# Last-unit tail reworked: gram-row stores of the final round split over the SP and Activation queues, tensor and scalar order of the last unit rearranged, gather pacing table retuned

A Trainium2 kernel in raw Bass, reviewed for correctness before it was run.

## The reference

~~~python
import numpy as np
import jax
import jax.numpy as jnp
def _softmax(x, axis=-1):
    return jax.nn.softmax(x, axis=axis)
def _gelu(x):
    return jax.nn.gelu(x, approximate=True)
def _silu(x):
    return jax.nn.silu(x)
def _sigmoid(x):
    return jax.nn.sigmoid(x)
def _layernorm(x, axis=-1, eps=1e-05):
    m = jnp.mean(x, axis=axis, keepdims=True)
    v = jnp.var(x, axis=axis, keepdims=True)
    return (x - m) / jnp.sqrt(v + eps)
def _scatter_add(tgt, idx, src, axis=0):
    return tgt.at[idx].add(src)
def _segment_sum(src, seg, n):
    return jax.ops.segment_sum(src, seg, n)
kernel_name = 'mk_dlrm_tower_d1_rec_r8_87a5d5'
def setup_inputs(seed: int=0):
    np.random.seed(seed)
    _w = jnp.asarray
    def _rec_inputs():
        import jax
        import jax.numpy as jnp
        _tk = jax.random.key(seed)
        dense_ctx = jax.random.normal(jax.random.fold_in(_tk, 190), (2048, 16), jnp.float32)
        ids = jnp.stack([jax.random.randint(jax.random.fold_in(_tk, 200 + f), (2048,), 0, v, jnp.int32) for f, v in enumerate([1250, 1250, 1250, 12500, 125000, 1250, 125000, 1000, 1000, 1000, 125000, 1000, 1000, 1250, 1250, 1000, 1250, 1000, 1000, 12500, 1000, 1250, 1000, 1250, 1000, 1000, 12500, 1000, 1000, 1250, 1250, 1250])], axis=1)
        tbl_0 = 0.05 * jax.random.normal(jax.random.fold_in(_tk, 500 + 0), (1250, 64), jnp.float32)
        tbl_1 = 0.05 * jax.random.normal(jax.random.fold_in(_tk, 500 + 1), (1250, 64), jnp.float32)
        tbl_2 = 0.05 * jax.random.normal(jax.random.fold_in(_tk, 500 + 2), (1250, 64), jnp.float32)
        tbl_3 = 0.05 * jax.random.normal(jax.random.fold_in(_tk, 500 + 3), (12500, 64), jnp.float32)
        tbl_4 = 0.05 * jax.random.normal(jax.random.fold_in(_tk, 500 + 4), (125000, 64), jnp.float32)
        tbl_5 = 0.05 * jax.random.normal(jax.random.fold_in(_tk, 500 + 5), (1250, 64), jnp.float32)
        tbl_6 = 0.05 * jax.random.normal(jax.random.fold_in(_tk, 500 + 6), (125000, 64), jnp.float32)
        tbl_7 = 0.05 * jax.random.normal(jax.random.fold_in(_tk, 500 + 7), (1000, 64), jnp.float32)
        tbl_8 = 0.05 * jax.random.normal(jax.random.fold_in(_tk, 500 + 8), (1000, 64), jnp.float32)
        tbl_9 = 0.05 * jax.random.normal(jax.random.fold_in(_tk, 500 + 9), (1000, 64), jnp.float32)
        tbl_10 = 0.05 * jax.random.normal(jax.random.fold_in(_tk, 500 + 10), (125000, 64), jnp.float32)
        tbl_11 = 0.05 * jax.random.normal(jax.random.fold_in(_tk, 500 + 11), (1000, 64), jnp.float32)
        tbl_12 = 0.05 * jax.random.normal(jax.random.fold_in(_tk, 500 + 12), (1000, 64), jnp.float32)
        tbl_13 = 0.05 * jax.random.normal(jax.random.fold_in(_tk, 500 + 13), (1250, 64), jnp.float32)
        tbl_14 = 0.05 * jax.random.normal(jax.random.fold_in(_tk, 500 + 14), (1250, 64), jnp.float32)
        tbl_15 = 0.05 * jax.random.normal(jax.random.fold_in(_tk, 500 + 15), (1000, 64), jnp.float32)
        tbl_16 = 0.05 * jax.random.normal(jax.random.fold_in(_tk, 500 + 16), (1250, 64), jnp.float32)
        tbl_17 = 0.05 * jax.random.normal(jax.random.fold_in(_tk, 500 + 17), (1000, 64), jnp.float32)
        tbl_18 = 0.05 * jax.random.normal(jax.random.fold_in(_tk, 500 + 18), (1000, 64), jnp.float32)
        tbl_19 = 0.05 * jax.random.normal(jax.random.fold_in(_tk, 500 + 19), (12500, 64), jnp.float32)
        tbl_20 = 0.05 * jax.random.normal(jax.random.fold_in(_tk, 500 + 20), (1000, 64), jnp.float32)
        tbl_21 = 0.05 * jax.random.normal(jax.random.fold_in(_tk, 500 + 21), (1250, 64), jnp.float32)
        tbl_22 = 0.05 * jax.random.normal(jax.random.fold_in(_tk, 500 + 22), (1000, 64), jnp.float32)
        tbl_23 = 0.05 * jax.random.normal(jax.random.fold_in(_tk, 500 + 23), (1250, 64), jnp.float32)
        tbl_24 = 0.05 * jax.random.normal(jax.random.fold_in(_tk, 500 + 24), (1000, 64), jnp.float32)
        tbl_25 = 0.05 * jax.random.normal(jax.random.fold_in(_tk, 500 + 25), (1000, 64), jnp.float32)
        tbl_26 = 0.05 * jax.random.normal(jax.random.fold_in(_tk, 500 + 26), (12500, 64), jnp.float32)
        tbl_27 = 0.05 * jax.random.normal(jax.random.fold_in(_tk, 500 + 27), (1000, 64), jnp.float32)
        tbl_28 = 0.05 * jax.random.normal(jax.random.fold_in(_tk, 500 + 28), (1000, 64), jnp.float32)
        tbl_29 = 0.05 * jax.random.normal(jax.random.fold_in(_tk, 500 + 29), (1250, 64), jnp.float32)
        tbl_30 = 0.05 * jax.random.normal(jax.random.fold_in(_tk, 500 + 30), (1250, 64), jnp.float32)
        tbl_31 = 0.05 * jax.random.normal(jax.random.fold_in(_tk, 500 + 31), (1250, 64), jnp.float32)
        _rk = jax.random.fold_in(_tk, 7)
        W_top1 = 0.0441942 * jax.random.normal(jax.random.fold_in(_tk, 801), (512, 512), jnp.float32)
        W_top2 = 0.0441942 * jax.random.normal(jax.random.fold_in(_tk, 802), (512, 256), jnp.float32)
        W_top3 = 0.0625 * jax.random.normal(jax.random.fold_in(_tk, 803), (256, 1), jnp.float32)
        b_top1 = jnp.zeros((512,), jnp.float32)
        b_top2 = jnp.zeros((256,), jnp.float32)
        return (dense_ctx, ids, tbl_0, tbl_1, tbl_2, tbl_3, tbl_4, tbl_5, tbl_6, tbl_7, tbl_8, tbl_9, tbl_10, tbl_11, tbl_12, tbl_13, tbl_14, tbl_15, tbl_16, tbl_17, tbl_18, tbl_19, tbl_20, tbl_21, tbl_22, tbl_23, tbl_24, tbl_25, tbl_26, tbl_27, tbl_28, tbl_29, tbl_30, tbl_31, W_top1, b_top1, W_top2, b_top2, W_top3)
    dense_ctx, ids, tbl_0, tbl_1, tbl_2, tbl_3, tbl_4, tbl_5, tbl_6, tbl_7, tbl_8, tbl_9, tbl_10, tbl_11, tbl_12, tbl_13, tbl_14, tbl_15, tbl_16, tbl_17, tbl_18, tbl_19, tbl_20, tbl_21, tbl_22, tbl_23, tbl_24, tbl_25, tbl_26, tbl_27, tbl_28, tbl_29, tbl_30, tbl_31, W_top1, b_top1, W_top2, b_top2, W_top3 = _rec_inputs()
    def _L0_rec_setup():
        import jax, jax.numpy as jnp
        import numpy as np
        NUM_FIELDS = 32
        key = jax.random.key(seed)
        x = jax.random.normal(key, (2048, NUM_FIELDS, 64), dtype=jnp.float32)
        return {'x': x}
    _L0_rec_all = _L0_rec_setup()
    _L0_rec_in = {k: v for k, v in _L0_rec_all.items() if k in ()}
    del _L0_rec_all
    return {'dense_ctx': dense_ctx, 'ids': ids, 'tbl_0': tbl_0, 'tbl_1': tbl_1, 'tbl_2': tbl_2, 'tbl_3': tbl_3, 'tbl_4': tbl_4, 'tbl_5': tbl_5, 'tbl_6': tbl_6, 'tbl_7': tbl_7, 'tbl_8': tbl_8, 'tbl_9': tbl_9, 'tbl_10': tbl_10, 'tbl_11': tbl_11, 'tbl_12': tbl_12, 'tbl_13': tbl_13, 'tbl_14': tbl_14, 'tbl_15': tbl_15, 'tbl_16': tbl_16, 'tbl_17': tbl_17, 'tbl_18': tbl_18, 'tbl_19': tbl_19, 'tbl_20': tbl_20, 'tbl_21': tbl_21, 'tbl_22': tbl_22, 'tbl_23': tbl_23, 'tbl_24': tbl_24, 'tbl_25': tbl_25, 'tbl_26': tbl_26, 'tbl_27': tbl_27, 'tbl_28': tbl_28, 'tbl_29': tbl_29, 'tbl_30': tbl_30, 'tbl_31': tbl_31, 'W_top1': W_top1, 'b_top1': b_top1, 'W_top2': W_top2, 'b_top2': b_top2, 'W_top3': W_top3}
def reference(dense_ctx, ids, tbl_0, tbl_1, tbl_2, tbl_3, tbl_4, tbl_5, tbl_6, tbl_7, tbl_8, tbl_9, tbl_10, tbl_11, tbl_12, tbl_13, tbl_14, tbl_15, tbl_16, tbl_17, tbl_18, tbl_19, tbl_20, tbl_21, tbl_22, tbl_23, tbl_24, tbl_25, tbl_26, tbl_27, tbl_28, tbl_29, tbl_30, tbl_31, W_top1, b_top1, W_top2, b_top2, W_top3):
    import jax
    import jax.numpy as jnp
    def _L0_rec_ref(x):
        import jax, jax.numpy as jnp
        import numpy as np
        NUM_FIELDS = 32
        n = x.shape[1]
        gram = jnp.einsum('bnd,bmd->bnm', x, x)
        rows, cols = jnp.triu_indices(n, k=1)
        inner_product = gram[:, rows, cols][..., None]
        return inner_product
    e = jnp.stack([tbl_0[ids[:, 0]], tbl_1[ids[:, 1]], tbl_2[ids[:, 2]], tbl_3[ids[:, 3]], tbl_4[ids[:, 4]], tbl_5[ids[:, 5]], tbl_6[ids[:, 6]], tbl_7[ids[:, 7]], tbl_8[ids[:, 8]], tbl_9[ids[:, 9]], tbl_10[ids[:, 10]], tbl_11[ids[:, 11]], tbl_12[ids[:, 12]], tbl_13[ids[:, 13]], tbl_14[ids[:, 14]], tbl_15[ids[:, 15]], tbl_16[ids[:, 16]], tbl_17[ids[:, 17]], tbl_18[ids[:, 18]], tbl_19[ids[:, 19]], tbl_20[ids[:, 20]], tbl_21[ids[:, 21]], tbl_22[ids[:, 22]], tbl_23[ids[:, 23]], tbl_24[ids[:, 24]], tbl_25[ids[:, 25]], tbl_26[ids[:, 26]], tbl_27[ids[:, 27]], tbl_28[ids[:, 28]], tbl_29[ids[:, 29]], tbl_30[ids[:, 30]], tbl_31[ids[:, 31]]], axis=1)
    z = _L0_rec_ref(e)
    z = z.reshape(z.shape[0], -1)
    h = jnp.concatenate([z, dense_ctx], axis=1)
    h = jnp.maximum(h @ W_top1 + b_top1, 0.0)
    h = jnp.maximum(h @ W_top2 + b_top2, 0.0)
    y = h @ W_top3
    return y
_drawn_inputs = setup_inputs
def setup_inputs(seed=0):
    import zlib
    import numpy as np
    out = dict(_drawn_inputs(seed))
    spreads = {'b_top1': (0.0, 0.1), 'b_top2': (0.0, 0.1)}
    factors = {}
    for name, (base, spread) in spreads.items():
        noise = np.random.default_rng([zlib.crc32(name.encode()), seed]).standard_normal(out[name].shape)
        drawn = base * np.exp(spread * noise) if base else spread * noise
        out[name] = jnp.asarray(drawn.astype(out[name].dtype))
    for name, factor in factors.items():
        out[name] = (out[name] * factor).astype(out[name].dtype)
    return out
~~~

## The kernel before

This version passed the check below.

~~~python
import itertools
from contextlib import ExitStack
import concourse.bass as bass
from concourse import mybir
F32 = mybir.dt.float32
F16 = mybir.dt.float16
BF16 = mybir.dt.bfloat16
I32 = mybir.dt.int32
ALU = mybir.AluOpType
ACT = mybir.ActivationFunctionType
BATCH, FIELDS, DIM, CTX = 2048, 32, 64, 16
P = 128
UNIT = 512
UNITS = BATCH // UNIT
HALF = UNIT // 2
ROUNDS = 2
KROWS = 125
PARTS = 3
SELECTED = [7, 8, 9, 11, 12, 15, 17, 18, 20, 22, 24, 25, 27, 28, 16, 21, 23, 29, 30, 31]
GATHERED = [f for f in range(FIELDS) if f not in SELECTED]
ORDER = GATHERED + SELECTED
N_SEL, N_GAT = len(SELECTED), len(GATHERED)
GROUPS = [range(k, min(k + 4, N_GAT)) for k in range(0, N_GAT, 4)]
N_PAIRS, N_TURNS = N_SEL // 2, len(GROUPS)
RING = 4
WIDE = 2
STAGE_SLOTS = 4
Q = 4
H1, H2 = 512, 256
J1, J2 = H1 // P, H2 // P
G_PITCH = 64
HALF_I = 8
CHUNKS = 4
LAST = UNITS - 1
PASSES = [(u, 0, UNIT) for u in range(LAST)] + [(LAST, HALF * r, HALF) for r in range(ROUNDS)]
MOVES = 3 * Q
NEAR_SPACERS, SPACERS = 1, 3
NEAR_SPACED = range(48, 62)
BEHIND = {48: (0, 0, 0), 50: (0, 0, 1), 52: (0, 0, 2), 54: (0, 0, 3),
          56: (0, 1, 0), 58: (0, 1, 1), 60: (0, 1, 2), 62: (0, 1, 3),
          90: (1, 0, 0), 92: (1, 0, 1), 94: (1, 0, 2), 96: (1, 0, 3),
          102: (1, 1, 0), 103: (1, 1, 1), 105: (1, 1, 2), 106: (1, 1, 3),
          139: (2, 0, 0), 141: (2, 0, 1), 143: (2, 0, 2), 145: (2, 0, 3),
          151: (2, 1, 0), 152: (2, 1, 1), 154: (2, 1, 2), 155: (2, 1, 3),
          189: (3, 0, 0), 190: (3, 0, 1), 191: (3, 0, 2)}
def sel_no(u, g):
    return N_PAIRS * u + g
def gat_no(u, r, x):
    return N_TURNS * (ROUNDS * u + r) + x
def emptied_no(u, r, b):
    return 2 * (ROUNDS * u + r) + b
def piece_no(u, g, half, at):
    return 4 * (N_PAIRS * u + g) + 2 * half + at
def pair_row(n, m):
    n, m = min(n, m), max(n, m)
    return n * (2 * FIELDS - 1 - n) // 2 + m - n - 1
def dlrm_tower_kernel(nc, chunks, ctx_t, ids_gat, ids_sel, tables, packed, w1, b1, w2, b2, w3, out):
    first_chunk = [sum(chunks[:k]) for k in range(N_SEL)]
    halves = [((0, c // 2), (c // 2, c)) for c in chunks]
    half_most = max(b - a for h in halves for a, b in h)
    pair_chunks = [(first_chunk[2 * g], chunks[2 * g] + chunks[2 * g + 1]) for g in range(N_PAIRS)]
    pair_most = max(k for _, k in pair_chunks)
    assert all(chunks[2 * g] == chunks[2 * g + 1] for g in range(N_PAIRS))
    with ExitStack() as ctx:
        def sb(name, shape, dt):
            return ctx.enter_context(nc.sbuf_tensor(name, shape, dt))
        def psum(name, shape, dt):
            return ctx.enter_context(nc.psum_tensor(name, shape, dt))
        def sem(name):
            return ctx.enter_context(nc.semaphore(name))
        ident = sb("ident", [P, P], F32)
        row_ids = {c: sb(f"row_ids{c}", [P, c], F32) for c in sorted(set(chunks))}
        gat_ids = sb("gat_ids", [P, UNITS * ROUNDS * 2 * N_GAT], I32)
        sel_ids = sb("sel_ids", [P, N_SEL * BATCH // P], I32)
        sel_f16 = sb("sel_f16", [P, N_SEL * BATCH // P], F16)
        ids_wide = sb("ids_wide", [P, N_SEL, UNIT], F16)
        tabs = sb("tabs", [P, sum(chunks), PARTS, DIM], BF16)
        onehot = sb("onehot", [P, RING, half_most, UNIT], BF16)
        rows = sb("rows", [P, ROUNDS, N_GAT, 2, DIM], F32)
        vecs = sb("vecs", [P, HALF, FIELDS], F32)
        work = sb("work", [P, FIELDS * P + Q * UNIT], F32)
        gram_sb = work[:, 0:FIELDS * P].rearrange("p (m x) -> p m x", m=FIELDS)
        z = work[:, FIELDS * P:].rearrange("p (c x) -> p c x", c=Q)
        gram_rows = gram_sb.rearrange("p m (r h i) -> p r h m i", r=ROUNDS, h=2)
        stage = [work[:, pair_most * DIM * t:pair_most * DIM * (t + 1)].rearrange("p (k d) -> p k d", d=DIM)
                 for t in range(STAGE_SLOTS)]
        w1_sb = sb("w1_sb", [P, Q, H1], F32)
        w2_sb = sb("w2_sb", [P, J1, H2], F32)
        w3_sb = sb("w3_sb", [P, J2], F32)
        b1_sb = sb("b1_sb", [P, J1], F32)
        b2_sb = sb("b2_sb", [P, J2], F32)
        h1 = sb("h1", [P, J1, UNIT], F32)
        h2 = sb("h2", [P, J2, UNIT], F32)
        spare = sb("spare", [P, 1], F32)
        y = [sb(f"y{b}", [1, UNIT], F32) for b in range(2)]
        sel_ps = psum("sel_ps", [P, 2, 512], F32)
        gat_ps = psum("gat_ps", [P, 2, 512], F32)
        gram_ps = psum("gram_ps", [P, 2, 16, FIELDS], F32)
        tower_ps = psum("tower_ps", [P, 2, UNIT], F32)
        ids_scratch = nc.dram_tensor("ids_scratch", (UNITS, N_SEL, UNIT), F16, kind="Internal").ap()
        products = [nc.dram_tensor(f"products{u}", ((FIELDS + 1) * G_PITCH, UNIT), F32, kind="Internal").ap()
                    for u in range(UNITS)]
        gat_ids_in = [sem(f"gat_ids_in{i}") for i in range(2)]
        sel_ids_in = sem("sel_ids_in")
        sel_f16_ready = sem("sel_f16_ready")
        scratch_out = sem("scratch_out")
        wide_in = [sem(f"wide_in{w}") for w in range(N_SEL // WIDE)]
        stage_in = [sem(f"stage_in{t}") for t in range(STAGE_SLOTS)]
        w_in = sem("w_in")
        ident_zero = sem("ident_zero")
        ident_ready = sem("ident_ready")
        row_ids_ready = sem("row_ids_ready")
        hi_ready = sem("hi_ready")
        rest_ready = sem("rest_ready")
        mid_ready = sem("mid_ready")
        tabs_ready = sem("tabs_ready")
        onehot_ready = sem("onehot_ready")
        onehot_used = sem("onehot_used")
        spaced = sem("spaced")
        rows_in = [[sem(f"rows_in{r}_{x}") for x in range(N_TURNS)] for r in range(ROUNDS)]
        sel_emptied = sem("sel_emptied")
        gat_full = sem("gat_full")
        gat_emptied = sem("gat_emptied")
        gram_half = sem("gram_half")
        gram_full = sem("gram_full")
        gram_emptied = sem("gram_emptied")
        products_out = sem("products_out")
        z_in = [sem(f"z_in{b}") for b in range(2)]
        h1_full = sem("h1_full")
        h1_ready = sem("h1_ready")
        h2_full = sem("h2_full")
        h2_ready = sem("h2_ready")
        y_full = sem("y_full")
        y_ready = sem("y_ready")
        y_out = [sem(f"y_out{b}") for b in range(2)]
        def sel_bank(u, g):
            if u == 1 and g in (2, 3):
                return tower_ps[:, g - 2, :]
            if u == 1 and g in (4, 5):
                return gat_ps[:, g - 4, :]
            return sel_ps[:, sel_no(u, g) % 2, :]
        block = ctx.enter_context(nc.Block())
        @block.sync
        def _(sp):
            def load_stage(g):
                c0, k = pair_chunks[g]
                if g >= STAGE_SLOTS:
                    sp.wait_ge(tabs_ready, g - STAGE_SLOTS + 1)
                sp.dma_start(stage[g % STAGE_SLOTS][:, 0:k, :], packed[:, c0:c0 + k, :])\
                  .then_inc(stage_in[g % STAGE_SLOTS], 16)
            def load_wide(u, w):
                if u > 0:
                    sp.wait_ge(onehot_ready, piece_no(u - 1, w, 1, 1) + 1)
                sp.dma_start(ids_wide[:, WIDE * w:WIDE * w + WIDE, :],
                             ids_scratch[u, WIDE * w:WIDE * w + WIDE, :].partition_broadcast(P))\
                  .then_inc(wide_in[w], 16)
            def rows_out(u, s, of, to):
                g = products[u][0:FIELDS * G_PITCH, :].rearrange("(n t) x -> n t x", t=G_PITCH)
                half = FIELDS // 2
                low, high = slice(32 * s, 32 * s + half), slice(32 * s + half, 32 * s + 32)
                sp.dma_start(g[0:half, 1:FIELDS, to], gram_sb[low, 1:FIELDS, of]).then_inc(products_out, 16)
                sp.dma_start(g[half:, half + 1:FIELDS, to], gram_sb[high, half + 1:FIELDS, of])\
                  .then_inc(products_out, 16)
                sp.dma_start(g[half:, FIELDS:FIELDS + half - 1, to], gram_sb[high, 0:half - 1, of])\
                  .then_inc(products_out, 16)
            def rows_back(v):
                u, x0, width = PASSES[v]
                at = slice(x0, x0 + width)
                if v > 0:
                    sp.wait_ge(h1_full, J1 * min(v, LAST))
                sp.dma_start(z[P - CTX:P, Q - 1, at], ctx_t[:, UNIT * u + x0:UNIT * u + x0 + width]).then_inc(z_in[v % 2], 16)
                sp.wait_ge(products_out, 16 * MOVES * (v + 1))
                for q in range(Q):
                    diagonals = products[u][q + 1:q + 1 + FIELDS * (G_PITCH + 1), at]\
                        .rearrange("(n t) x -> n t x", t=G_PITCH + 1)[:, 0:4 * Q:4, :]
                    if q < Q - 1:
                        sp.dma_start(z[32 * q:32 * q + 32, :, at], diagonals).then_inc(z_in[v % 2], 16)
                    else:
                        half = FIELDS // 2
                        sp.dma_start(z[32 * q:32 * q + 32, 0:Q - 1, at], diagonals[:, 0:Q - 1, :]).then_inc(z_in[v % 2], 16)
                        sp.dma_start(z[32 * q:32 * q + half, Q - 1, at], diagonals[0:half, Q - 1, :]).then_inc(z_in[v % 2], 16)
            def store(v):
                u, x0, width = PASSES[v]
                sp.wait_ge(y_ready, v + 1)
                sp.dma_start(out[UNIT * u + x0:UNIT * u + x0 + width, :].rearrange("s a -> a s"), y[v % 2][:, 0:width])\
                  .then_inc(y_out[v % 2], 16)
            first = ROUNDS * 2 * N_GAT
            sp.dma_start(gat_ids[:, 0:first], ids_gat[:, 0:first]).then_inc(gat_ids_in[0], 16)
            sp.wait_ge(sel_f16_ready, 1)
            sp.dma_start(ids_scratch.rearrange("u k x -> (u k x)").rearrange("(p x) -> p x", p=P), sel_f16[:])\
              .then_inc(scratch_out, 16)
            sp.wait_ge(scratch_out, 16)
            load_wide(0, 0)
            load_stage(2)
            load_wide(0, 1)
            load_stage(3)
            sp.dma_start(gat_ids[:, first:], ids_gat[:, first:]).then_inc(gat_ids_in[1], 16)
            for w in range(2, N_SEL // WIDE):
                load_wide(0, w)
            for g in range(STAGE_SLOTS, N_PAIRS):
                load_stage(g)
            sp.dma_start(w1_sb[:], w1).then_inc(w_in, 16)
            sp.dma_start(w2_sb[:], w2).then_inc(w_in, 16)
            sp.dma_start(b1_sb[:], b1).then_inc(w_in, 16)
            sp.dma_start(b2_sb[:], b2).then_inc(w_in, 16)
            sp.dma_start(w3_sb[:], w3).then_inc(w_in, 16)
            for u in range(LAST):
                for w in range(N_PAIRS):
                    load_wide(u + 1, w)
                sp.wait_ge(gram_emptied, 2 * emptied_no(u + 1, 0, 0))
                for s in range(Q):
                    rows_out(u, s, slice(0, P), slice(P * s, P * s + P))
                rows_back(u)
                if u > 0:
                    store(u - 1)
            for r in range(ROUNDS):
                if r == 0:
                    sp.wait_ge(gram_emptied, 2 * emptied_no(LAST, 1, 0))
                else:
                    sp.wait_ge(gram_emptied, 2 * emptied_no(LAST + 1, 0, 0))
                for s in range(Q):
                    rows_out(LAST, s, slice(64 * r, 64 * r + 64), slice(HALF * r + 64 * s, HALF * r + 64 * s + 64))
                rows_back(LAST + r)
            store(LAST - 1)
            store(LAST)
            store(LAST + 1)
            sp.wait_ge(y_out[0], 16 * 3)
            sp.wait_ge(y_out[1], 16 * 2)
        @block.gpsimd
        def _(pool):
            nc.gpsimd.memset(ident[:], 0.0).then_inc(ident_zero, 1)
            for c, t in row_ids.items():
                nc.gpsimd.iota(t[:], pattern=[[1, c]], base=0, channel_multiplier=c,
                               allow_small_or_imprecise_dtypes=True).then_inc(row_ids_ready, 1)
            pool.wait_ge(ident_zero, 1)
            nc.gpsimd.affine_select(out=ident[:], in_=ident[:], compare_op=ALU.not_equal, fill=1.0, base=0,
                                    pattern=[[-1, P]], channel_multiplier=1).then_inc(ident_ready, 1)
            count = itertools.count()
            def spacer():
                n = next(count)
                if n > 0:
                    pool.wait_ge(spaced, n)
                nc.gpsimd.memset(spare[:], 0.0).then_inc(spaced, 1)
            def gather(u, r, x, k, h):
                at = ((u * ROUNDS + r) * 2 + h) * N_GAT + k
                nc.gpsimd.indirect_dma_start(
                    out=rows[:, r, k, h, :], out_offset=None, in_=tables[GATHERED[k]],
                    in_offset=bass.IndirectOffsetOnAxis(ap=gat_ids[:, at:at + 1], axis=0)).then_inc(rows_in[r][x], 16)
            def chunk_done(u, r, c):
                pool.wait_ge(gram_full if c % 2 == 1 else gram_half, emptied_no(u, r, c // 2) + 1)
            for u in range(UNITS):
                if u < 2:
                    pool.wait_ge(gat_ids_in[u], 16)
                of_unit = [(r, x, k, h) for r in range(ROUNDS) for x in range(N_TURNS) for k in GROUPS[x] for h in range(2)]
                for n, (r, x, k, h) in enumerate(of_unit):
                    if u > 0 and k == GROUPS[x].start and h == 0:
                        pool.wait_ge(gat_full, gat_no(u - 1, r, x) + 1)
                    if len(of_unit) * u + n in BEHIND:
                        chunk_done(*BEHIND[len(of_unit) * u + n])
                    gather(u, r, x, k, h)
                    for _ in range(NEAR_SPACERS if len(of_unit) * u + n in NEAR_SPACED else SPACERS):
                        spacer()
        @block.scalar
        def _(act):
            def high(g):
                act.wait_ge(stage_in[g % STAGE_SLOTS], 16 * (g // STAGE_SLOTS + 1))
                c0, k = pair_chunks[g]
                nc.scalar.copy(tabs[:, c0:c0 + k, 0, :], stage[g % STAGE_SLOTS][:, 0:k, :]).then_inc(hi_ready, 1)
            def middle(g):
                act.wait_ge(rest_ready, g + 1)
                c0, k = pair_chunks[g]
                nc.scalar.copy(tabs[:, c0:c0 + k, 1, :], stage[g % STAGE_SLOTS][:, 0:k, :]).then_inc(mid_ready, 1)
            def selected(u, g):
                act.wait_ge(onehot_used, piece_no(u, g, 1, 1) + 1)
                for at in range(2):
                    for h in range(2):
                        last = nc.scalar.copy(vecs[DIM * h:DIM * h + DIM, :, N_GAT + 2 * g + at],
                                              sel_bank(u, g)[DIM * at:DIM * at + DIM, HALF * h:HALF * h + HALF])
                last.then_inc(sel_emptied, 1)
            def gathered(u, r, x):
                n = gat_no(u, r, x)
                act.wait_ge(gat_full, n + 1)
                at, fields = GROUPS[x].start, len(GROUPS[x])
                nc.scalar.copy(vecs[:, P * r:P * r + P, at:at + fields],
                               gat_ps[:, n % 2, 0:P * fields].rearrange("p (f j) -> p j f", f=fields))\
                  .then_inc(gat_emptied, 1)
            def gram(u, r, b, halves):
                if r == 0 and b == 0 and u > 0:
                    act.wait_ge(products_out, 16 * MOVES * u)
                act.wait_ge(gram_full, emptied_no(u, r, b) + 1)
                for h in halves:
                    nc.scalar.copy(gram_rows[:, r, h, :, 16 * b:16 * b + 16],
                                   gram_ps[:, h, :, :].rearrange("p i m -> p m i")).then_inc(gram_emptied, 1)
            def layer1(v, j):
                width = PASSES[v][2]
                act.wait_ge(h1_full, J1 * v + j + 1)
                nc.scalar.activation(h1[:, j, 0:width], tower_ps[:, (v + j) % 2, 0:width], ACT.Relu,
                                     bias=b1_sb[:, j:j + 1]).then_inc(h1_ready, 1)
            def layer2(v, outs=range(J2)):
                width = PASSES[v][2]
                for o in outs:
                    act.wait_ge(h2_full, J2 * v + o + 1)
                    nc.scalar.activation(h2[:, o, 0:width], tower_ps[:, (v + o) % 2, 0:width], ACT.Relu,
                                         bias=b2_sb[:, o:o + 1]).then_inc(h2_ready, 1)
            def layer3(v):
                width = PASSES[v][2]
                act.wait_ge(y_full, v + 1)
                if v > 1:
                    act.wait_ge(y_out[v % 2], 16 * (v // 2))
                nc.scalar.copy(y[v % 2][:, 0:width], tower_ps[0:1, v % 2, 0:width]).then_inc(y_ready, 1)
            act.dma_start(sel_ids[:], ids_sel).then_inc(sel_ids_in, 16)
            for g in range(2):
                act.dma_start(stage[g][:, 0:pair_chunks[g][1], :],
                              packed[:, pair_chunks[g][0]:pair_chunks[g][0] + pair_chunks[g][1], :])\
                   .then_inc(stage_in[g], 16)
            high(0)
            middle(0)
            high(1)
            high(2)
            middle(1)
            high(3)
            middle(2)
            middle(3)
            for g in range(2):
                selected(0, g)
                high(g + 4)
                middle(g + 4)
            for u in range(UNITS):
                for g in range(2, N_PAIRS):
                    selected(u, g)
                    if g == 2 and u > 1:
                        layer3(u - 2)
                    if u == 0 and g + 4 < N_PAIRS:
                        high(g + 4)
                        middle(g + 4)
                    if g >= N_PAIRS - N_TURNS:
                        gathered(u, 0, g - N_PAIRS + N_TURNS)
                if u == 0:
                    act.wait_ge(w_in, 16 * 5)
                else:
                    layer1(u - 1, 0)
                    layer1(u - 1, 1)
                gram(u, 0, 0, (0, 1))
                if u > 0:
                    layer1(u - 1, 2)
                    layer1(u - 1, 3)
                if u == 0:
                    for x in range(N_TURNS):
                        gathered(u, 1, x)
                gram(u, 0, 1, (0, 1))
                if u > 0:
                    for x in range(N_TURNS):
                        gathered(u, 1, x)
                if u == LAST:
                    layer2(u - 1, (0,))
                gram(u, 1, 0, (0, 1) if u < LAST else (0,))
                if u == LAST:
                    layer2(u - 1, (1,))
                    layer3(u - 1)
                    gram(u, 1, 1, (0,))
                else:
                    if u > 0:
                        layer2(u - 1, (0,))
                    act.wait_ge(gram_full, emptied_no(u, 1, 1) + 1)
                    selected(u + 1, 0)
                    if u > 0:
                        layer2(u - 1, (1,))
                    selected(u + 1, 1)
            for v in (LAST, LAST + 1):
                for j in range(J1):
                    layer1(v, j)
                layer2(v)
                layer3(v)
        @block.vector
        def _(dve):
            dve.wait_ge(sel_ids_in, 16)
            nc.vector.tensor_copy(sel_f16[:], sel_ids[:]).then_inc(sel_f16_ready, 1)
            dve.wait_ge(row_ids_ready, len(row_ids))
            def rest(g):
                dve.wait_ge(hi_ready, g + 1)
                c0, k = pair_chunks[g]
                piece = stage[g % STAGE_SLOTS][:, 0:k, :]
                nc.vector.tensor_tensor(piece, piece, tabs[:, c0:c0 + k, 0, :], ALU.subtract).then_inc(rest_ready, 1)
            def low(g):
                dve.wait_ge(mid_ready, g + 1)
                c0, k = pair_chunks[g]
                nc.vector.tensor_tensor(tabs[:, c0:c0 + k, 2, :], stage[g % STAGE_SLOTS][:, 0:k, :],
                                        tabs[:, c0:c0 + k, 1, :], ALU.subtract).then_inc(tabs_ready, 1)
            def one_hots(u, g, half):
                if half == 0:
                    dve.wait_ge(wide_in[g], 16 * (u + 1))
                for at in range(2):
                    k, n = 2 * g + at, piece_no(u, g, half, at)
                    if n >= RING:
                        dve.wait_ge(onehot_used, n - RING + 1)
                    c0, c1 = halves[k][half]
                    for c in range(c0, c1):
                        last = nc.vector.tensor_scalar(onehot[:, n % RING, c - c0, :], ids_wide[:, k, :],
                                                       row_ids[chunks[k]][:, c:c + 1], None, ALU.is_equal)
                    last.then_inc(onehot_ready, 1)
            def gram(u, r, b, halves):
                dve.wait_ge(gram_full, emptied_no(u, r, b) + 1)
                for h in halves:
                    nc.vector.tensor_copy(gram_rows[:, r, h, :, 16 * b:16 * b + 16],
                                          gram_ps[:, h, :, :].rearrange("p i m -> p m i")).then_inc(gram_emptied, 1)
            rest(0)
            low(0)
            one_hots(0, 0, 0)
            rest(1)
            one_hots(0, 0, 1)
            low(1)
            rest(2)
            for g in range(1, N_PAIRS):
                one_hots(0, g, 0)
                if g + 1 < N_PAIRS:
                    low(g + 1)
                one_hots(0, g, 1)
                if g + 2 < N_PAIRS:
                    rest(g + 2)
            for u in range(1, UNITS):
                for g in range(N_PAIRS):
                    one_hots(u, g, 0)
                    if u == 1 and g == 5:
                        gram(0, 1, 1, (0, 1))
                    one_hots(u, g, 1)
                    if u > 1 and g == 2:
                        gram(u - 1, 1, 1, (0, 1))
            for b in range(2):
                gram(LAST, 1, b, (1,))
        @block.tensor
        def _(pe):
            def select(u, g, parts=(0, 1)):
                n = sel_no(u, g)
                if u == 1 and g in (4, 5) and parts[0] == 0:
                    pe.wait_ge(gat_emptied, gat_no(0, 1, N_TURNS - 1) + 1)
                elif u == 1 and g in (6, 7) and parts[0] == 0:
                    pe.wait_ge(sel_emptied, n - 5)
                elif n >= 2 and parts[0] == 0 and not (u == 1 and g in (2, 3)):
                    pe.wait_ge(sel_emptied, n - 1)
                if u == 0:
                    pe.wait_ge(tabs_ready, g + 1)
                last = [None, None]
                for half in parts:
                    pe.wait_ge(onehot_ready, piece_no(u, g, half, 1) + 1)
                    c0, c1 = halves[2 * g][half]
                    for c in range(c0, c1):
                        for part in range(PARTS):
                            for at in range(2):
                                k = 2 * g + at
                                last[at] = nc.tensor.matmul(
                                    sel_bank(u, g)[DIM * at:DIM * at + DIM, :], tabs[:, first_chunk[k] + c, part, :],
                                    onehot[:, piece_no(u, g, half, at) % RING, c - c0, :],
                                    start=(c == 0 and part == 0), stop=(c == chunks[k] - 1 and part == PARTS - 1),
                                    skip_group_check=True)
                    for at in range(2):
                        last[at].then_inc(onehot_used, 1)
            def turn(u, r, x):
                n = gat_no(u, r, x)
                if u == 1 and r == 0 and x < 2:
                    pe.wait_ge(sel_emptied, sel_no(1, 5 if n % 2 == 1 else 4) + 1)
                elif n >= 2:
                    pe.wait_ge(gat_emptied, n - 1)
                pe.wait_ge(rows_in[r][x], 16 * 2 * len(GROUPS[x]) * (u + 1))
                for at, k in enumerate(GROUPS[x]):
                    last = nc.tensor.transpose(gat_ps[:, n % 2, P * at:P * at + P],
                                               rows[:, r, k, :, :].rearrange("p h d -> p (h d)"), ident[:])
                last.then_inc(gat_full, 1)
            def gram(u, r, c):
                b = c // 2
                if c == 0:
                    pe.wait_ge(sel_emptied, N_PAIRS * (u + 1))
                    pe.wait_ge(gat_emptied, gat_no(u, r, N_TURNS - 1) + 1)
                if c % 2 == 0 and emptied_no(u, r, b) > 0:
                    pe.wait_ge(gram_emptied, 2 * emptied_no(u, r, b))
                for i in range(HALF_I * (c % 2), HALF_I * (c % 2) + HALF_I):
                    for h in range(2):
                        for s in range(Q):
                            v = vecs[DIM * h:DIM * h + DIM, P * r + 32 * s + 16 * b + i, :]
                            last = nc.tensor.matmul(gram_ps[32 * s:32 * s + 32, h, i, :], v, v, start=True, stop=True,
                                                    skip_group_check=True)
                last.then_inc(gram_full if c % 2 == 1 else gram_half, 1)
            def layer1(v, j, parts=(0, 1)):
                u, x0, width = PASSES[v]
                if parts[0] == 0:
                    if j == 0:
                        pe.wait_ge(z_in[v % 2], 16 * 6 * (v // 2 + 1))
                    if j == 1 and v > 0:
                        pe.wait_ge(y_ready, v)
                    if j >= 2:
                        pe.wait_ge(h1_ready, J1 * v + j - 1)
                for c in range(2 * parts[0], 2 * parts[-1] + 2):
                    last = nc.tensor.matmul(tower_ps[:, (v + j) % 2, 0:width], w1_sb[:, c, P * j:P * j + P],
                                            z[:, c, x0:x0 + width], start=(c == 0), stop=(c == Q - 1), skip_group_check=True)
                if parts[-1] == 1:
                    last.then_inc(h1_full, 1)
            def layer2(v, o, inner=range(J1)):
                width = PASSES[v][2]
                for j in inner:
                    if o == 0:
                        pe.wait_ge(h1_ready, J1 * v + max(j, 2) + 1)
                    last = nc.tensor.matmul(tower_ps[:, (v + o) % 2, 0:width], w2_sb[:, j, P * o:P * o + P],
                                            h1[:, j, 0:width], start=(j == 0), stop=(j == J1 - 1), skip_group_check=True)
                if J1 - 1 in inner:
                    last.then_inc(h2_full, 1)
            def layer3(v):
                width = PASSES[v][2]
                for o in range(J2):
                    pe.wait_ge(h2_ready, J2 * v + o + 1)
                    last = nc.tensor.matmul(tower_ps[0:1, v % 2, 0:width], w3_sb[:, o:o + 1], h2[:, o, 0:width],
                                            start=(o == 0), stop=(o == J2 - 1))
                last.then_inc(y_full, 1)
            select(0, 0)
            select(0, 1)
            pe.wait_ge(ident_ready, 1)
            for u in range(UNITS):
                for g in range(6 if u == 1 else 2, N_PAIRS):
                    select(u, g)
                    if g == 2 and u > 1:
                        layer3(u - 2)
                    if g >= N_PAIRS - N_TURNS:
                        turn(u, 0, g - N_PAIRS + N_TURNS)
                if u == 0:
                    for c in range(CHUNKS):
                        if c == 2:
                            turn(0, 1, 0)
                            turn(0, 1, 1)
                        if c == 3:
                            turn(0, 1, 2)
                        select(1, c // 2, (c % 2,))
                        gram(0, 0, c)
                    select(1, 2)
                    gram(0, 1, 0)
                    select(1, 3, (0,))
                    gram(0, 1, 1)
                    select(1, 3, (1,))
                    gram(0, 1, 2)
                    select(1, 4, (0,))
                    gram(0, 1, 3)
                    select(1, 4, (1,))
                    select(1, 5)
                    pe.wait_ge(w_in, 16 * 5)
                elif u < LAST:
                    for c in range(CHUNKS):
                        layer1(u - 1, c)
                        gram(u, 0, c)
                    turn(u, 1, 0)
                    turn(u, 1, 1)
                    select(u + 1, 0)
                    for x in range(2, N_TURNS):
                        turn(u, 1, x)
                    select(u + 1, 1, (0,))
                    gram(u, 1, 0)
                    select(u + 1, 1, (1,))
                    gram(u, 1, 1)
                    layer2(u - 1, 0)
                    gram(u, 1, 2)
                    layer2(u - 1, 1, range(0, J1 // 2))
                    gram(u, 1, 3)
                    layer2(u - 1, 1, range(J1 // 2, J1))
                else:
                    for c in range(CHUNKS):
                        layer1(u - 1, c)
                        gram(u, 0, c)
                    for x in range(N_TURNS):
                        turn(u, 1, x)
                    layer2(u - 1, 0)
                    gram(u, 1, 0)
                    layer2(u - 1, 1, range(0, J1 // 2))
                    gram(u, 1, 1)
                    layer2(u - 1, 1, range(J1 // 2, J1))
                    gram(u, 1, 2)
                    layer3(u - 1)
                    gram(u, 1, 3)
            for v in (LAST, LAST + 1):
                for j in range(J1):
                    layer1(v, j)
                layer2(v, 0)
                layer2(v, 1)
                layer3(v)
_INS = ["dense_ctx", "ids"] + [f"tbl_{f}" for f in range(FIELDS)] + ["W_top1", "b_top1", "W_top2", "b_top2", "W_top3"]
def laid_out(np, inputs):
    given = {name: np.asarray(inputs[name]) for name in _INS}
    ids = given["ids"].reshape(UNITS, UNIT, FIELDS)
    ids = np.stack([(ids[u].reshape(Q, ROUNDS, 2, 32, FIELDS).transpose(2, 1, 0, 3, 4) if u < LAST else
                     ids[u].reshape(ROUNDS, Q, 2, 32, FIELDS).transpose(2, 0, 1, 3, 4)) for u in range(UNITS)])
    w1 = given["W_top1"]
    rows = np.zeros((P, Q), np.int64)
    for q in range(Q):
        for n in range(32):
            for c in range(Q):
                d = 4 * c + q + 1
                if d == 16 and n >= 16:
                    rows[32 * q + n, c] = FIELDS * (FIELDS - 1) // 2 + n - 16
                else:
                    rows[32 * q + n, c] = pair_row(ORDER[n], ORDER[(n + d) % FIELDS])
    packed = np.zeros((P, sum(given[f"tbl_{f}"].shape[0] // KROWS for f in SELECTED), DIM), np.float32)
    at = 0
    for f in SELECTED:
        c = given[f"tbl_{f}"].shape[0] // KROWS
        packed[0:KROWS, at:at + c, :] = given[f"tbl_{f}"].reshape(KROWS, c, DIM)
        at += c
    laid = {
        "ctx_t": given["dense_ctx"].T,
        "ids_gat": ids[..., GATHERED].transpose(3, 4, 0, 2, 1, 5).reshape(P, -1),
        "ids_sel": ids[..., SELECTED].transpose(0, 5, 1, 2, 3, 4).reshape(P, -1),
        **{f"tbl_{f}": given[f"tbl_{f}"] for f in GATHERED},
        "packed": packed,
        "w1": w1[rows.reshape(-1)].reshape(P, Q, H1),
        "b1": given["b_top1"].reshape(J1, P).T,
        "w2": given["W_top2"].reshape(J1, P, H2).transpose(1, 0, 2),
        "b2": given["b_top2"].reshape(J2, P).T,
        "w3": given["W_top3"].reshape(J2, P).T,
    }
    return {name: np.ascontiguousarray(a) for name, a in laid.items()}
def kernel(**inputs):
    import numpy as _np
    import concourse.bacc as _bacc
    from concourse import mybir as _mybir
    from concourse.bass_utils import run_bass_kernel_spmd as _run
    nc = _bacc.Bacc("TRN2", target_bir_lowering=False, num_devices=1)
    arrays, args = {}, {}
    for name, a in laid_out(_np, inputs).items():
        arrays[f"in_{name}_dram"] = a
        args[name] = nc.dram_tensor(f"in_{name}_dram", a.shape, _mybir.dt.from_np(a.dtype), kind="ExternalInput").ap()
    out = nc.dram_tensor("out_0_dram", (BATCH, 1), _mybir.dt.float32, kind="ExternalOutput").ap()
    tables = {f: args[f"tbl_{f}"] for f in GATHERED}
    chunks = [inputs[f"tbl_{f}"].shape[0] // KROWS for f in SELECTED]
    dlrm_tower_kernel(nc, chunks, args["ctx_t"], args["ids_gat"], args["ids_sel"], tables, args["packed"], args["w1"],
                      args["b1"], args["w2"], args["b2"], args["w3"], out)
    r = _run(nc, [arrays], core_ids=[0])
    return r.results[0]["out_0_dram"]
~~~

## The change

The change shortens the tail of the kernel. In the last unit the second layer of pass 2 is cut into halves placed between the gram chunks, so the final gram products come out earlier. The twelve stores of the final round's gram rows are then shared between two issuing queues: SP keeps slices 0 and 1, and the Activation queue takes slices 2 and 3. The `BEHIND` and `NEAR_SPACED` tables are shifted so that gathers keep pace with the gram chunks.

~~~diff
--- before.py
+++ after.py
@@ -34,16 +34,16 @@
 LAST = UNITS - 1
 PASSES = [(u, 0, UNIT) for u in range(LAST)] + [(LAST, HALF * r, HALF) for r in range(ROUNDS)]
 MOVES = 3 * Q
 NEAR_SPACERS, SPACERS = 1, 3
-NEAR_SPACED = range(48, 62)
+NEAR_SPACED = range(48, 63)
 BEHIND = {48: (0, 0, 0), 50: (0, 0, 1), 52: (0, 0, 2), 54: (0, 0, 3),
-          56: (0, 1, 0), 58: (0, 1, 1), 60: (0, 1, 2), 62: (0, 1, 3),
-          90: (1, 0, 0), 92: (1, 0, 1), 94: (1, 0, 2), 96: (1, 0, 3),
-          102: (1, 1, 0), 103: (1, 1, 1), 105: (1, 1, 2), 106: (1, 1, 3),
-          139: (2, 0, 0), 141: (2, 0, 1), 143: (2, 0, 2), 145: (2, 0, 3),
-          151: (2, 1, 0), 152: (2, 1, 1), 154: (2, 1, 2), 155: (2, 1, 3),
-          189: (3, 0, 0), 190: (3, 0, 1), 191: (3, 0, 2)}
+          57: (0, 1, 0), 59: (0, 1, 1), 61: (0, 1, 2), 63: (0, 1, 3),
+          87: (1, 0, 0), 89: (1, 0, 1), 91: (1, 0, 2), 93: (1, 0, 3),
+          99: (1, 1, 0), 100: (1, 1, 1), 102: (1, 1, 2), 103: (1, 1, 3),
+          137: (2, 0, 0), 139: (2, 0, 1), 141: (2, 0, 2), 143: (2, 0, 3),
+          149: (2, 1, 0), 150: (2, 1, 1), 152: (2, 1, 2), 153: (2, 1, 3),
+          187: (3, 0, 0), 189: (3, 0, 1), 191: (3, 0, 2)}
 def sel_no(u, g):
     return N_PAIRS * u + g
 def gat_no(u, r, x):
     return N_TURNS * (ROUNDS * u + r) + x
@@ -138,8 +138,17 @@
                 return tower_ps[:, g - 2, :]
             if u == 1 and g in (4, 5):
                 return gat_ps[:, g - 4, :]
             return sel_ps[:, sel_no(u, g) % 2, :]
+        def rows_out(queue, u, s, of, to):
+            g = products[u][0:FIELDS * G_PITCH, :].rearrange("(n t) x -> n t x", t=G_PITCH)
+            half = FIELDS // 2
+            low, high = slice(32 * s, 32 * s + half), slice(32 * s + half, 32 * s + 32)
+            queue.dma_start(g[0:half, 1:FIELDS, to], gram_sb[low, 1:FIELDS, of]).then_inc(products_out, 16)
+            queue.dma_start(g[half:, half + 1:FIELDS, to], gram_sb[high, half + 1:FIELDS, of]).then_inc(products_out, 16)
+            queue.dma_start(g[half:, FIELDS:FIELDS + half - 1, to], gram_sb[high, 0:half - 1, of]).then_inc(products_out, 16)
+        def round_rows_out(queue, r, s):
+            rows_out(queue, LAST, s, slice(64 * r, 64 * r + 64), slice(HALF * r + 64 * s, HALF * r + 64 * s + 64))
         block = ctx.enter_context(nc.Block())
         @block.sync
         def _(sp):
             def load_stage(g):
@@ -153,17 +162,8 @@
                     sp.wait_ge(onehot_ready, piece_no(u - 1, w, 1, 1) + 1)
                 sp.dma_start(ids_wide[:, WIDE * w:WIDE * w + WIDE, :],
                              ids_scratch[u, WIDE * w:WIDE * w + WIDE, :].partition_broadcast(P))\
                   .then_inc(wide_in[w], 16)
-            def rows_out(u, s, of, to):
-                g = products[u][0:FIELDS * G_PITCH, :].rearrange("(n t) x -> n t x", t=G_PITCH)
-                half = FIELDS // 2
-                low, high = slice(32 * s, 32 * s + half), slice(32 * s + half, 32 * s + 32)
-                sp.dma_start(g[0:half, 1:FIELDS, to], gram_sb[low, 1:FIELDS, of]).then_inc(products_out, 16)
-                sp.dma_start(g[half:, half + 1:FIELDS, to], gram_sb[high, half + 1:FIELDS, of])\
-                  .then_inc(products_out, 16)
-                sp.dma_start(g[half:, FIELDS:FIELDS + half - 1, to], gram_sb[high, 0:half - 1, of])\
-                  .then_inc(products_out, 16)
             def rows_back(v):
                 u, x0, width = PASSES[v]
                 at = slice(x0, x0 + width)
                 if v > 0:
@@ -208,19 +208,19 @@
                 for w in range(N_PAIRS):
                     load_wide(u + 1, w)
                 sp.wait_ge(gram_emptied, 2 * emptied_no(u + 1, 0, 0))
                 for s in range(Q):
-                    rows_out(u, s, slice(0, P), slice(P * s, P * s + P))
+                    rows_out(sp, u, s, slice(0, P), slice(P * s, P * s + P))
                 rows_back(u)
                 if u > 0:
                     store(u - 1)
             for r in range(ROUNDS):
                 if r == 0:
                     sp.wait_ge(gram_emptied, 2 * emptied_no(LAST, 1, 0))
                 else:
                     sp.wait_ge(gram_emptied, 2 * emptied_no(LAST + 1, 0, 0))
-                for s in range(Q):
-                    rows_out(LAST, s, slice(64 * r, 64 * r + 64), slice(HALF * r + 64 * s, HALF * r + 64 * s + 64))
+                for s in range(Q if r == 0 else Q // 2):
+                    round_rows_out(sp, r, s)
                 rows_back(LAST + r)
             store(LAST - 1)
             store(LAST)
             store(LAST + 1)
@@ -350,15 +350,17 @@
                 gram(u, 0, 1, (0, 1))
                 if u > 0:
                     for x in range(N_TURNS):
                         gathered(u, 1, x)
+                gram(u, 1, 0, (0, 1) if u < LAST else (0,))
                 if u == LAST:
                     layer2(u - 1, (0,))
-                gram(u, 1, 0, (0, 1) if u < LAST else (0,))
-                if u == LAST:
+                    gram(u, 1, 1, (0,))
                     layer2(u - 1, (1,))
+                    act.wait_ge(gram_emptied, 2 * emptied_no(LAST + 1, 0, 0))
+                    round_rows_out(act, 1, 2)
                     layer3(u - 1)
-                    gram(u, 1, 1, (0,))
+                    round_rows_out(act, 1, 3)
                 else:
                     if u > 0:
                         layer2(u - 1, (0,))
                     act.wait_ge(gram_full, emptied_no(u, 1, 1) + 1)
@@ -562,16 +564,17 @@
                         layer1(u - 1, c)
                         gram(u, 0, c)
                     for x in range(N_TURNS):
                         turn(u, 1, x)
-                    layer2(u - 1, 0)
                     gram(u, 1, 0)
+                    layer2(u - 1, 0, range(0, J1 // 2))
+                    gram(u, 1, 1)
+                    layer2(u - 1, 0, range(J1 // 2, J1))
+                    gram(u, 1, 2)
                     layer2(u - 1, 1, range(0, J1 // 2))
-                    gram(u, 1, 1)
+                    gram(u, 1, 3)
                     layer2(u - 1, 1, range(J1 // 2, J1))
-                    gram(u, 1, 2)
                     layer3(u - 1)
-                    gram(u, 1, 3)
             for v in (LAST, LAST + 1):
                 for j in range(J1):
                     layer1(v, j)
                 layer2(v, 0)
~~~

## The check

The check is the build for the chip, then a run in the instruction-level simulator with its race detector on. The run must end, and the outputs must be finite and agree with the reference within bounds. The ways it can end:

A. it passes
B. a data race: two accesses to the same memory (SBUF, PSUM or DRAM) that nothing orders, a PSUM bank conflict among them
C. a semaphore race: a wait that different increments can meet, or an increment or clear that is not ordered with a wait and can change what the wait sees
D. deadlock or hang: instructions wait on each other for ever, whether the build finds the cycle, the simulator stops, or the run times out
E. NaN or inf turns up in an output or on the way
F. wrong values: finite, but they differ from the reference by more than the check allows
G. a read of memory that was never written or still holds another tile's data, or an access out of bounds
H. the build refuses the kernel: no space, an operand or instruction that the hardware rules do not allow, or a check of the builder such as low-precision accumulation
I. the chip stops the program with an error

## The review, before the run

**Gather pacing.** Each unit has 48 gathers, 24 per round and 8 per turn. A `BEHIND` entry deadlocks only if its chunk needs a gather issued at or after it.
- Entries 48 to 63 wait for unit 0 chunks, which need gathers 0 to 47.
- 87 to 93 wait for `(1,0,c)`, which needs gathers up to 71. `turn(1,1,x)` comes after `gram(1,0,3)`.
- 99 to 103 need gathers up to 95, and 137 to 143 need up to 119.
- 149 to 153 need up to 143, and 187 to 191 need up to 167.

No cycle. Reuse of `rows` is still guarded by `gat_full`, so the table only paces.

**Tensor and scalar order in the last unit.**
- `gram(3,1,0)` needs `gram_emptied` 28 and `gat_emptied` 24. Both are signalled earlier in ACT's order.
- `layer2(2,0)` needs `h1_ready` 11, then 12, both already issued.
- `gram(3,1,2)` needs `gram_emptied` 30. ACT's half of `gram(3,1,0)` now precedes its `layer2`, and DVE supplies the other half.
- ACT's `gram(3,1,1,(0,))` needs `gram_full` 16, which PE reaches without waiting for later ACT work.
- `layer3(2)` needs `h2_ready` 5 and 6, and `y_out[0]` at 16 comes from `store(0)`.

No cycle.

**PSUM.** `layer2(2,0)` accumulates in tower bank 0 after `h1_ready` 11 frees it. `layer2(2,1)` uses bank 1 after `h1_ready` 12. The interleaved gram matmuls write the separate gram banks, so their `start` flags cannot clear an open tower group. `layer1(3,0)` follows `layer3(2)`, which waits for `h2_ready` 6. `layer1(3,1)` waits for `y_ready` 3. Safe.

**Data of the moved stores.** ACT waits for `gram_emptied >= 32`, the total of all copies, so `gram_sb[.., 64:128]` is complete. Destination columns `HALF*r + 64*s` are disjoint from round 0's columns and from the columns `rows_back(3)` reads. Shapes match the old SP stores, and `act.dma_start` is already used. Safe.

**`products_out`, the least trusted place.** Its total is right: 3·12 + 12 + 6 + 6 = 60 DMAs, and the last wait is 16·12·5 = 960. The wait before it is the problem.

For pass 3, SP issues 12 round-0 stores, and `rows_back(3)` does `sp.wait_ge(products_out, 16 * MOVES * (v + 1))`, which is 768. That value is meant to mean the 36 old stores plus the 12 of round 0.

Previously SP itself issued every round-1 store, after passing that wait, so only one set of increments could reach 768. Now ACT issues six round-1 stores that increment the same semaphore. Their guard is `act.wait_ge(gram_emptied, 2 * emptied_no(LAST + 1, 0, 0))`, which covers only PSUM copies by ACT and DVE.

Possible sources of an ordering edge, each followed back:
- ACT's last `products_out` wait is 576, in `gram(3,0,0)`, and covers passes 0 to 2 only.
- PE's round-1 grams wait on `gram_emptied`, `gat_emptied` and `sel_emptied`.
- `layer2(2)` and `layer3(2)` depend on pass 2's `z_in`, not pass 3's.
- `gram(3,1,*)` writes the other 64 columns, so it never waits for round 0's stores.

So no edge runs from the landing of round 0's stores, or from SP's 768 wait, to ACT's stores. Eleven round-0 completions plus one from ACT also make 768. `rows_back(3)` could then read `products[3]` before a round-0 row lands. The DMA page of the Trainium skill says transfers from different issuing queues run on the same 16 engines and that nothing orders DMAs across those engines, so the queues supply no order.

In practice round 0's stores start several gram chunks before ACT's, so the simulated numbers will probably be right. A detector that works from ordering should still reject the wait. A separate semaphore for the ACT stores, or an ACT wait for `products_out` 768, would close it.

**Other shared semaphores.** `gram_emptied` mixes ACT and DVE, but PE's waits at 28 and 30 gate later increments. `z_in` alternates by pass and each reuse follows `h1_full`. Both are safe.

A 0.20, B 0.06, C 0.68, D 0.02, E 0.01, F 0.01, G 0.01, H 0.01, I 0.00

Forecast: C

## The result

The version failed with a semaphore race.

~~~text
SemaphoreRace: Activation (I-2357) increments semaphore 142:products_out from 816 to 832 and is not ordered after SP (I-228)'s wait for it >= 768, which can be met by SP (I-213) (incremented it to 592), SP (I-214) (incremented it to 608), SP (I-215) (incremented it to 624), SP (I-216) (incremented it to 640), SP (I-217) (incremented it to 656), SP (I-218) (incremented it to 672), SP (I-219) (incremented it to 688), SP (I-220) (incremented it to 704), SP (I-221) (incremented it to 720), SP (I-222) (incremented it to 736), SP (I-223) (incremented it to 752), SP (I-224) (incremented it to 768) and also by SP (I-214) (incremented it to 608), SP (I-215) (incremented it to 624), SP (I-216) (incremented it to 640), SP (I-217) (incremented it to 656), SP (I-218) (incremented it to 672), SP (I-219) (incremented it to 688), SP (I-220) (incremented it to 704), SP (I-221) (incremented it to 720), SP (I-222) (incremented it to 736), SP (I-223) (incremented it to 752), SP (I-224) (incremented it to 768) and this update: on hardware the wait may pass after either.
~~~

## The repair

A later version passed the same check. Against the failing version:

~~~diff
--- before.py
+++ after.py
@@ -125,6 +125,7 @@
         gram_full = sem("gram_full")
         gram_emptied = sem("gram_emptied")
         products_out = sem("products_out")
+        last_rows_out = sem("last_rows_out")
         z_in = [sem(f"z_in{b}") for b in range(2)]
         h1_full = sem("h1_full")
         h1_ready = sem("h1_ready")
@@ -139,15 +140,15 @@
             if u == 1 and g in (4, 5):
                 return gat_ps[:, g - 4, :]
             return sel_ps[:, sel_no(u, g) % 2, :]
-        def rows_out(queue, u, s, of, to):
+        def rows_out(queue, done, u, s, of, to):
             g = products[u][0:FIELDS * G_PITCH, :].rearrange("(n t) x -> n t x", t=G_PITCH)
             half = FIELDS // 2
             low, high = slice(32 * s, 32 * s + half), slice(32 * s + half, 32 * s + 32)
-            queue.dma_start(g[0:half, 1:FIELDS, to], gram_sb[low, 1:FIELDS, of]).then_inc(products_out, 16)
-            queue.dma_start(g[half:, half + 1:FIELDS, to], gram_sb[high, half + 1:FIELDS, of]).then_inc(products_out, 16)
-            queue.dma_start(g[half:, FIELDS:FIELDS + half - 1, to], gram_sb[high, 0:half - 1, of]).then_inc(products_out, 16)
-        def round_rows_out(queue, r, s):
-            rows_out(queue, LAST, s, slice(64 * r, 64 * r + 64), slice(HALF * r + 64 * s, HALF * r + 64 * s + 64))
+            queue.dma_start(g[0:half, 1:FIELDS, to], gram_sb[low, 1:FIELDS, of]).then_inc(done, 16)
+            queue.dma_start(g[half:, half + 1:FIELDS, to], gram_sb[high, half + 1:FIELDS, of]).then_inc(done, 16)
+            queue.dma_start(g[half:, FIELDS:FIELDS + half - 1, to], gram_sb[high, 0:half - 1, of]).then_inc(done, 16)
+        def round_rows_out(queue, done, r, s):
+            rows_out(queue, done, LAST, s, slice(64 * r, 64 * r + 64), slice(HALF * r + 64 * s, HALF * r + 64 * s + 64))
         block = ctx.enter_context(nc.Block())
         @block.sync
         def _(sp):
@@ -169,7 +170,11 @@
                 if v > 0:
                     sp.wait_ge(h1_full, J1 * min(v, LAST))
                 sp.dma_start(z[P - CTX:P, Q - 1, at], ctx_t[:, UNIT * u + x0:UNIT * u + x0 + width]).then_inc(z_in[v % 2], 16)
-                sp.wait_ge(products_out, 16 * MOVES * (v + 1))
+                if v <= LAST:
+                    sp.wait_ge(products_out, 16 * MOVES * (v + 1))
+                else:
+                    sp.wait_ge(products_out, 16 * (MOVES * v + MOVES // 2))
+                    sp.wait_ge(last_rows_out, 16 * (MOVES // 2))
                 for q in range(Q):
                     diagonals = products[u][q + 1:q + 1 + FIELDS * (G_PITCH + 1), at]\
                         .rearrange("(n t) x -> n t x", t=G_PITCH + 1)[:, 0:4 * Q:4, :]
@@ -209,7 +214,7 @@
                     load_wide(u + 1, w)
                 sp.wait_ge(gram_emptied, 2 * emptied_no(u + 1, 0, 0))
                 for s in range(Q):
-                    rows_out(sp, u, s, slice(0, P), slice(P * s, P * s + P))
+                    rows_out(sp, products_out, u, s, slice(0, P), slice(P * s, P * s + P))
                 rows_back(u)
                 if u > 0:
                     store(u - 1)
@@ -219,7 +224,7 @@
                 else:
                     sp.wait_ge(gram_emptied, 2 * emptied_no(LAST + 1, 0, 0))
                 for s in range(Q if r == 0 else Q // 2):
-                    round_rows_out(sp, r, s)
+                    round_rows_out(sp, products_out, r, s)
                 rows_back(LAST + r)
             store(LAST - 1)
             store(LAST)
@@ -357,9 +362,9 @@
                     gram(u, 1, 1, (0,))
                     layer2(u - 1, (1,))
                     act.wait_ge(gram_emptied, 2 * emptied_no(LAST + 1, 0, 0))
-                    round_rows_out(act, 1, 2)
+                    round_rows_out(act, last_rows_out, 1, 2)
                     layer3(u - 1)
-                    round_rows_out(act, 1, 3)
+                    round_rows_out(act, last_rows_out, 1, 3)
                 else:
                     if u > 0:
                         layer2(u - 1, (0,))
~~~

## Which parts matter

Each of these was run through the same check:

- only the part of the repair at lines 128 to 128 (from `z_in = [sem(f"z_in{b}") for b in range(2)]`) of the failing version: failed with a semaphore race, as before
- the repair without its part at lines 172 to 172 (from `sp.wait_ge(products_out, 16 * MOVES * (v + 1))`) of the failing version: deadlocked ("DeadlockException: Deadlock detected! / simulate(): machine quiescent with 46 timeline(s) still parked — deadlock: /   core 0 I-2382: parked on SemWait { wait: SyncWait { sync_type: semaphore, id: 146, ant_name: Some("h1_full"), wait_mode: sem_ge_imm, wait_value: Some(17), wait_reg: None }, receive_overhead_ns: 8 }")

## Why

**The fault.** `products_out` counts landed gram-row stores, 16 per store.
- Units 0 to 2 issue 12 stores each, so the count stands at 36 × 16 = 576.
- SP's round 0 of the last unit adds 12 stores and reaches 768.
- `rows_back(3)` then runs `sp.wait_ge(products_out, 16 * MOVES * (v + 1))`, which is 16 × 12 × 4 = 768. It reads `products[3]` after that.

In the older kernel SP also issued every round-1 store, after that wait in its own program order. Only the first 48 stores could bring the count to 768.

The change moves two slices of round 1, six stores, to the Activation queue: `round_rows_out(act, 1, 2)` and `round_rows_out(act, 1, 3)`. They still increment `products_out`. Their guard is `act.wait_ge(gram_emptied, 2 * emptied_no(LAST + 1, 0, 0))`, value 32. That shows that all gram copies are done and says nothing about round 0's stores having landed. ACT's last wait on `products_out` is 576, in `gram(3,0,0)`. So ACT's stores are not ordered after SP's wait for 768.

The tool prints that arithmetic. The wait can be met by I-213 to I-224, twelve increments from 592 to 768. It can also be met by I-214 to I-224 plus the Activation increment, again twelve. In the second case I-213 has not landed.

**The repair.** `last_rows_out` is a new semaphore, and both ACT calls pass it as `done`. `products_out` then receives increments from SP only, so 768 again means exactly the first 48 stores.

The final wait has to be split to match. SP contributes 768 + 6 × 16 = 864 to `products_out`, hence `16 * (MOVES * v + MOVES // 2)` at v = 4. ACT contributes 96 to `last_rows_out`, hence `16 * (MOVES // 2)`.

This is a cure: each wait on these two semaphores now has one possible set of contributors, and the last pass still waits for all twelve round-1 stores.

**What the part runs show.** Declaring the semaphore alone failed with the same race, since nothing uses it. Leaving out the split wait deadlocked, and the code gives the chain:
- SP in `rows_back(4)` issues the context load and then waits for `products_out` at 960. The count can reach only 864. The remaining `z` loads stand after that wait and never issue.
- PE's `layer1(4, 0)` waits for `z_in[0]` at 16 × 6 × 3 = 288. Passes 0 and 2 plus the context load give 208. The matmuls that would raise `h1_full` come after this wait.
- ACT's `layer1(4, 0)` waits for `h1_full` at 4 × 4 + 0 + 1 = 17, the parked wait the tool prints.

So the split wait is needed once ACT's increments are rerouted, but rerouting them is what removes the race. The `done` parameter and the edited SP calls are plumbing for it; they were not run apart.

The `BEHIND` and `NEAR_SPACED` values and the reordered tensor and scalar work are not the fault. The repair leaves them as they are and the kernel passes.

**Not settled.** The message names one increment, 816 to 832. Three increments past 768 came before it, and the text does not say whose they were or which of the six ACT stores I-2357 is. By the code all six have the same weak guard. Keeping one semaphore and making ACT wait for `products_out` at 768 before its stores would also exclude the mixed count by the code's arithmetic (not run).

## On a chip

It could do harm: if an ACT store's increments arrive while a round-0 store is still in flight, SP's reload in `rows_back(3)` can read rows of `products[3]` that the store has not written yet and give wrong outputs with no error. This rests on the code and on the DMA page of the Trainium skill, which says that two DMAs in flight sharing one semaphore can let a wait pass early. How often the order goes wrong is not shown, and in the simulated run the twelve SP increments were the ones that reached 768.

## The review in hindsight

The review was right in cause and letter. The deciding step was asking who could supply SP's 768 once a second queue shared the semaphore: "Eleven round-0 completions plus one from ACT also make 768." The tool prints that same pair of sets.

It did not stop at the correct total of 960, which would have looked like proof of safety. It followed each candidate edge back: ACT's wait at 576, the grams' waits, pass 2's `z_in`. It found none that led from round 0's stores to ACT's.

Of the two remedies it offered, the separate semaphore is the one that was run and passed. It did not say that this remedy also needs the last wait split into 864 and 96, without which the kernel deadlocks. The other remedy, an ACT wait for 768, was not run.

## What to carry to other kernels

When work that increments a semaphore moves to another engine's queue, recheck every intermediate wait on that semaphore as well as the final total. For each wait, ask whether an increment from the new queue can arrive before it passes and stand in for one that has not landed. If the moved stream gets its own semaphore, recompute every wait that counted its increments and add there a wait on the new semaphore: a wait left at the old total may never be met, as here, and a lowered wait alone no longer covers the moved work.
